# A change to a kernel

A Trainium2 kernel in raw Bass. Each change is traced through the code before it is run; then its result is given, and at the end why.

## The inputs

From the reference program:

~~~python
kernel_name = 'mk_lm_tower_d1_tok_ids1024_r4_81226e'
~~~

The reference program's inputs, by name, type and shape:

~~~text
x: int32 [32, 512]
L0_tok_weight: float32 [50257, 256]
L0_tok_keep_mask: float32 [50257, 1]
L0_attn_in_proj_w: float32 [768, 256]
L0_attn_conv_w: float32 [512, 1, 4]
L0_attn_conv_b: float32 [512]
L0_attn_x_proj_w: float32 [128, 512]
L0_attn_dt_proj_w: float32 [512, 512]
L0_attn_dt_proj_b: float32 [512]
L0_attn_A_log: float32 [512, 64]
L0_attn_D: float32 [512]
L0_attn_out_proj_w: float32 [256, 512]
L0_ffn_weight: float32 [256, 256]
L0_ffn_bias: float32 [256]
~~~

## The kernel

This version passes the check below.

~~~python
from contextlib import ExitStack
import math
import concourse.bass as bass
from concourse import mybir
F32 = mybir.dt.float32
F32R = mybir.dt.float32r
F8 = mybir.dt.float8e4
I32 = mybir.dt.int32
ALU = mybir.AluOpType
ACT = mybir.ActivationFunctionType
AX = mybir.AxisListType
P = 128
LN_EPS = 1e-5
DECAY = 0.9
BLOCK = 32
FP6_MAX = 7.5
SCALE_FLOOR = 1e-30
TO_F8 = 2.0 ** -6
NUDGE = 2.0 ** -20
def lm_tower_kernel(nc, x, table, in_wT, conv_w, conv_b, dt_wT, dt_b, out_wT, ffn_w, ffn_b, out):
    NSEQ, _, C = x.shape
    T = C * P
    D = table.shape[1] - 1
    DI = dt_wT.shape[0]
    TAPS = conv_w.shape[2]
    M = DI // P
    KD = D // P
    NB = D // BLOCK
    RING = 4
    assert T == 512 and KD == 2 and M == 4 and C == 4 and TAPS == 4 and NSEQ % RING == 0
    out_rows = out.rearrange("s (c p) d -> s p c d", p=P)
    with ExitStack() as ctx:
        def sb(name, shape, dt=F32):
            return ctx.enter_context(nc.sbuf_tensor(name, shape, dt))
        def psum(name, shape):
            return ctx.enter_context(nc.psum_tensor(name, shape, F32))
        def sem(name):
            return ctx.enter_context(nc.semaphore(name))
        in_hi, in_lo = sb("in_hi", [P, KD, DI + D], F32R), sb("in_lo", [P, KD, DI + D], F32R)
        dt_hi, dt_lo = sb("dt_hi", [P, M, DI], F32R), sb("dt_lo", [P, M, DI], F32R)
        ow_hi, ow_lo = sb("ow_hi", [P, M, D], F32R), sb("ow_lo", [P, M, D], F32R)
        ffn_hi, ffn_lo = sb("ffn_hi", [P, KD, D], F32R), sb("ffn_lo", [P, KD, D], F32R)
        bias_hi = sb("bias_hi", [2, D], F32R)
        bias_rows = sb("bias_rows", [2, D], F32R)
        bias_in = sb("bias_in", [2, D])
        minus_row1 = sb("minus_row1", [2, 1])
        ones2 = sb("ones2", [2, P], F32R)
        cw = sb("cw", [P, M, TAPS])
        cb = sb("cb", [P, M])
        dtb = sb("dtb", [P, M])
        gate_b = sb("gate_b", [P, M])
        ident = sb("ident", [P, P])
        decay = sb("decay", [P, T])
        neg_half = sb("neg_half", [P, C])
        ids = sb("ids", [P, 2, C], I32)
        rows = sb("rows", [P, RING, C, D + 1])
        h = rows[:, :, :, 0:D]
        n1 = sb("n1", [P, C, D])
        nT_hi, nT_lo = sb("nT_hi", [P, 2, KD, T], F32R), sb("nT_lo", [P, 2, KD, T], F32R)
        u = sb("u", [P, M, T])
        u_hi, u_lo = sb("u_hi", [P, M, T], F32R), sb("u_lo", [P, M, T], F32R)
        g = sb("g", [P, M, T])
        y = sb("y", [P, M, T])
        y_hi, y_lo = sb("y_hi", [P, M, T], F32R), sb("y_lo", [P, M, T], F32R)
        h2 = sb("h2", [P, 2, C, D])
        n2 = sb("n2", [P, C, D])
        q8 = sb("q8", [P, C * NB, BLOCK], F8)
        xd = sb("xd", [P, C, D])
        xT_hi, xT_lo = sb("xT_hi", [P, KD, T], F32R), sb("xT_lo", [P, KD, T], F32R)
        stats1, stats2 = sb("stats1", [P, C, 6]), sb("stats2", [P, C, 6])
        mv1, mv2 = sb("mv1", [P, C, 2]), sb("mv2", [P, C, 2])
        ve1, ve2 = sb("ve1", [P, C]), sb("ve2", [P, C])
        rstd1, rstd2 = sb("rstd1", [P, C]), sb("rstd2", [P, C])
        nmr1, nmr2 = sb("nmr1", [P, C]), sb("nmr2", [P, C])
        amax, bscale, brecip = sb("amax", [P, C * NB]), sb("bscale", [P, C * NB]), sb("brecip", [P, C * NB])
        in_stage = g[:].rearrange("p m t -> p (m t)")[:, 0:KD * (DI + D)].rearrange("p (k o) -> p k o", k=KD)
        dt_stage = y
        ow_stage = u[:].rearrange("p m t -> p (m t)")[:, 0:M * D].rearrange("p (k o) -> p k o", k=M)
        fw = h2[:, 0, 0:KD, :]
        fv = h2[:, 0, KD:2 * KD, :]
        fq_near = h2[:, 1, 0:KD, :]
        fq_low = h2[:, 1, KD:2 * KD, :]
        fmid = n2[:, 0:KD, :]
        fabove = n2[:, KD:2 * KD, :]
        fd = xd[:, 0:KD, :]
        psT = psum("psT", [P, KD, T])
        psU = psum("psU", [P, 2, T])
        psZ = psum("psZ", [P, 2, T])
        psO = psum("psO", [P, C, D])
        in_loaded, dt_loaded, ow_loaded, small_loaded, ffn_loaded = (
            sem(n) for n in ("in_loaded", "dt_loaded", "ow_loaded", "small_loaded", "ffn_loaded"))
        zeroed, ident_ready, const_ready = sem("zeroed"), sem("ident_ready"), sem("const_ready")
        in_hi_ready, in_lo_ready = sem("in_hi_ready"), sem("in_lo_ready")
        dt_hi_ready, dt_lo_ready = sem("dt_hi_ready"), sem("dt_lo_ready")
        ow_scaled, ow_hi_ready, ow_lo_ready = sem("ow_scaled"), sem("ow_hi_ready"), sem("ow_lo_ready")
        bias_hi_ready, bias_ready, gate_b_ready = sem("bias_hi_ready"), sem("bias_ready"), sem("gate_b_ready")
        ffn_step, ffn_t_psum, ffn_hi_ready, ffn_lo_ready = (
            sem(n) for n in ("ffn_step", "ffn_t_psum", "ffn_hi_ready", "ffn_lo_ready"))
        ids_loaded = [sem(f"ids_loaded{b}") for b in range(2)]
        gathered = [sem(f"gathered{b}") for b in range(RING)]
        stored = [sem(f"stored{b}") for b in range(2)]
        GATHERS = C * 16
        h_ready, bn1_done, aggr1_done, var1_ready, rstd1_ready, nmr1_ready, n1_ready, t1_psum = (
            sem(n) for n in ("h_ready", "bn1_done", "aggr1_done", "var1_ready", "rstd1_ready", "nmr1_ready",
                             "n1_ready", "t1_psum"))
        nT_hi_ready, nT_lo_ready = sem("nT_hi_ready"), sem("nT_lo_ready")
        u_psum = [sem(f"u_psum{m}") for m in range(M)]
        tap3_done = [sem(f"tap3_done{m}") for m in range(M)]
        tap2_done = [sem(f"tap2_done{m}") for m in range(M)]
        tap1_done = [sem(f"tap1_done{m}") for m in range(M)]
        u_ready = [sem(f"u_ready{m}") for m in range(M)]
        u_hi_ready = [sem(f"u_hi_ready{m}") for m in range(M)]
        u_lo_ready = [sem(f"u_lo_ready{m}") for m in range(M)]
        z_psum = [sem(f"z_psum{m}") for m in range(M)]
        tanh_ready = [sem(f"tanh_ready{m}") for m in range(M)]
        gated = [sem(f"gated{m}") for m in range(M)]
        y_ready = [sem(f"y_ready{m}") for m in range(M)]
        y_hi_ready = [sem(f"y_hi_ready{m}") for m in range(M)]
        y_lo_ready = [sem(f"y_lo_ready{m}") for m in range(M)]
        o_psum = [sem(f"o_psum{b}") for b in range(2)]
        h2_ready = [sem(f"h2_ready{b}") for b in range(2)]
        bn2_done, aggr2_done, var2_ready, rstd2_ready, nmr2_ready, n2_ready = (
            sem(n) for n in ("bn2_done", "aggr2_done", "var2_ready", "rstd2_ready", "nmr2_ready", "n2_ready"))
        amax_ready, bscale_ready, brecip_ready, q_ready, xd_ready, t2_psum = (
            sem(n) for n in ("amax_ready", "bscale_ready", "brecip_ready", "q_ready", "xd_ready", "t2_psum"))
        xT_hi_ready, xT_lo_ready = sem("xT_hi_ready"), sem("xT_lo_ready")
        f_psum, result_ready = sem("f_psum"), sem("result_ready")
        def f32(ap):
            return ap.bitcast(F32)
        def later(v):
            return not isinstance(v, int) or v > 0
        class Step:
            def __init__(self, s, r, turn):
                self.s, self.r, self.turn = s, r % RING, turn
                self.b, self.nb = r % 2, (r + 1) % 2
                known = isinstance(s, int)
                self.main = not known or 0 <= s < NSEQ
                self.back = not known or 0 <= s - 1 < NSEQ
                self.tail = not known or 0 <= s - 2 < NSEQ
                self.front = not known or s + 1 < NSEQ
                self.gather = not known or 0 <= s and s + 2 < NSEQ
            def ring(self, k):
                return (self.r + k) % RING, self.turn + (self.r + k) // RING + 1
            def pair(self, k):
                return 2 * self.turn + (self.r + k) // 2 + 1
        def steps(eng, step):
            first = 2
            for s in range(-1, first):
                step(Step(s, s % RING, s // RING))
            turns = (NSEQ - first - 2) // RING
            with eng.Fori(0, turns) as turn:
                for r in range(first, first + RING):
                    step(Step(RING * turn + r, r, turn + r // RING))
            for s in range(first + RING * turns, NSEQ + 2):
                step(Step(s, s % RING, s // RING))
        block = ctx.enter_context(nc.Block())
        @block.sync
        def _(sp):
            for b in range(2):
                sp.dma_start(ids[:, b, :], x[b]).then_inc(ids_loaded[b], 16)
            sp.dma_start(in_stage, in_wT.rearrange("(k p) o -> p k o", p=P)).then_inc(in_loaded, 16)
            sp.dma_start(cw[:], conv_w).then_inc(small_loaded, 16)
            sp.dma_start(cb[:], conv_b).then_inc(small_loaded, 16)
            sp.dma_start(dtb[:], dt_b).then_inc(small_loaded, 16)
            for r in range(2):
                sp.dma_start(bias_in[r:r + 1, :], ffn_b.rearrange("(a n) -> a n", a=1)).then_inc(small_loaded, 16)
            sp.dma_start(dt_stage[:], dt_wT.rearrange("(k p) o -> p k o", p=P)).then_inc(dt_loaded, 16)
            sp.dma_start(ow_stage, out_wT.rearrange("(k p) o -> p k o", p=P)).then_inc(ow_loaded, 16)
            sp.dma_start(fw, ffn_w.rearrange("(t p) k -> p t k", p=P)).then_inc(ffn_loaded, 16)
            def step(st):
                s = st.s
                if st.gather:
                    ring, turn = st.ring(0)
                    sp.wait_ge(gathered[ring], GATHERS * turn)
                    sp.dma_start(ids[:, st.b, :], x[s + 2]).then_inc(ids_loaded[st.b], 16)
                if st.tail:
                    sp.wait_ge(result_ready, s - 1)
                    sp.dma_start(out_rows[s - 2], h2[:, st.b]).then_inc(stored[st.b], 16)
            steps(sp, step)
            for b in range(2):
                sp.wait_ge(stored[b], 16 * (NSEQ // 2))
        @block.gpsimd
        def _(pool):
            pool.memset(ident[:], 0.0).then_inc(zeroed, 1)
            pool.memset(decay[:], DECAY).then_inc(const_ready, 1)
            pool.memset(neg_half[:], -0.5).then_inc(const_ready, 1)
            pool.memset(f32(ones2[:]), 1.0).then_inc(const_ready, 1)
            pool.wait_ge(zeroed, 1)
            pool.affine_select(out=ident[:], in_=ident[:], compare_op=ALU.not_equal, fill=1.0, base=0,
                               pattern=[[-1, P]], channel_multiplier=1).then_inc(ident_ready, 1)
            def gather(b, ring):
                for c in range(C):
                    at = bass.IndirectOffsetOnAxis(ap=ids[:, b, c:c + 1], axis=0)
                    pool.indirect_dma_start(out=rows[:, ring, c, :], out_offset=None, in_=table,
                                            in_offset=at).then_inc(gathered[ring], 16)
            for n in range(2):
                pool.wait_ge(ids_loaded[n], 16)
                gather(n, n)
            pool.wait_ge(const_ready, 3)
            def step(st):
                s = st.s
                if st.main:
                    for m in range(M):
                        pool.wait_ge(u_hi_ready[m], s + 1)
                        if m == 0 and later(s):
                            pool.wait_ge(z_psum[M - 1], s)
                        pool.tensor_tensor(u_lo[:, m, :], u[:, m, :], f32(u_hi[:, m, :]),
                                           ALU.subtract).then_inc(u_lo_ready[m], 1)
                if st.gather:
                    pool.wait_ge(ids_loaded[st.b], 16 * st.pair(2))
                    if later(s - 1):
                        pool.wait_ge(h2_ready[1], s - 1)
                if st.front:
                    pool.wait_ge(var1_ready, s + 2)
                    pool.tensor_tensor(rstd1[:], ve1[:], neg_half[:], ALU.pow).then_inc(rstd1_ready, 1)
                if st.back:
                    pool.wait_ge(var2_ready, s)
                    pool.tensor_tensor(rstd2[:], ve2[:], neg_half[:], ALU.pow).then_inc(rstd2_ready, 1)
                if st.gather:
                    gather(st.b, st.ring(2)[0])
                if st.main:
                    for m in range(M):
                        pool.wait_ge(y_hi_ready[m], s + 1)
                        if m == 0 and later(s):
                            pool.wait_ge(o_psum[1], s)
                        pool.tensor_tensor(y_lo[:, m, :], y[:, m, :], f32(y_hi[:, m, :]),
                                           ALU.subtract).then_inc(y_lo_ready[m], 1)
            steps(pool, step)
        @block.scalar
        def _(act):
            act.wait_ge(in_loaded, 16)
            act.activation(in_hi[:], in_stage, ACT.Copy).then_inc(in_hi_ready, 1)
            act.wait_ge(small_loaded, 80)
            act.activation(bias_hi[:], bias_in[:], ACT.Copy).then_inc(bias_hi_ready, 1)
            act.wait_ge(dt_loaded, 16)
            act.activation(dt_hi[:], dt_stage[:], ACT.Copy).then_inc(dt_hi_ready, 1)
            act.wait_ge(ow_scaled, 1)
            act.activation(ow_hi[:], ow_stage, ACT.Copy).then_inc(ow_hi_ready, 1)
            act.wait_ge(ffn_t_psum, 1)
            act.activation(ffn_hi[:], psU[:, :, 0:D], ACT.Copy).then_inc(ffn_hi_ready, 1)
            act.wait_ge(in_lo_ready, 1)
            act.wait_ge(dt_lo_ready, 1)
            act.wait_ge(ow_lo_ready, 1)
            act.wait_ge(ffn_lo_ready, 1)
            act.wait_ge(gate_b_ready, 1)
            def step(st):
                s, nb = st.s, st.nb
                def first_tap(m):
                    act.wait_ge(u_psum[m], s + 1)
                    if later(s):
                        act.wait_ge(gated[m], s)
                    act.activation(u[:, m, :], psU[:, m % 2, :], ACT.Identity, bias=cb[:, m:m + 1],
                                   scale=cw[:, m, TAPS - 1:TAPS]).then_inc(tap3_done[m], 1)
                def split_u(m):
                    act.wait_ge(u_ready[m], s + 1)
                    if m == 0 and later(s):
                        act.wait_ge(z_psum[M - 1], s)
                    act.activation(u_hi[:, m, :], u[:, m, :], ACT.Copy).then_inc(u_hi_ready[m], 1)
                def tanh(m):
                    act.wait_ge(z_psum[m], s + 1)
                    if later(s):
                        act.wait_ge(y_ready[m], s)
                    act.activation(g[:, m, :], psZ[:, m % 2, :], ACT.Tanh, bias=gate_b[:, m:m + 1],
                                   scale=0.5).then_inc(tanh_ready[m], 1)
                def split_y(m):
                    act.wait_ge(y_ready[m], s + 1)
                    if m == 0 and later(s):
                        act.wait_ge(o_psum[1], s)
                    act.activation(y_hi[:, m, :], y[:, m, :], ACT.Copy).then_inc(y_hi_ready[m], 1)
                def mask_rows():
                    ring, turn = st.ring(1)
                    act.wait_ge(gathered[ring], GATHERS * turn)
                    for c in range(C):
                        ins = act.activation(h[:, ring, c, :], h[:, ring, c, :], ACT.Copy,
                                             scale=rows[:, ring, c, D:D + 1])
                    ins.then_inc(h_ready, 1)
                def normalise1():
                    ring = st.ring(1)[0]
                    act.wait_ge(nmr1_ready, s + 2)
                    if later(s + 1):
                        act.wait_ge(t1_psum, s + 1)
                    for c in range(C):
                        ins = act.activation(n1[:, c, :], h[:, ring, c, :], ACT.Identity, bias=nmr1[:, c:c + 1],
                                             scale=rstd1[:, c:c + 1])
                    ins.then_inc(n1_ready, 1)
                def normalise2():
                    act.wait_ge(nmr2_ready, s)
                    if later(s - 1):
                        act.wait_ge(q_ready, s - 1)
                    for c in range(C):
                        ins = act.activation(n2[:, c, :], h2[:, nb, c, :], ACT.Identity, bias=nmr2[:, c:c + 1],
                                             scale=rstd2[:, c:c + 1])
                    ins.then_inc(n2_ready, 1)
                if st.main:
                    first_tap(0)
                    first_tap(1)
                    split_u(0)
                    split_u(1)
                    first_tap(2)
                    first_tap(3)
                if st.front:
                    mask_rows()
                if st.main:
                    split_u(2)
                    split_u(3)
                if st.front:
                    normalise1()
                if st.main:
                    tanh(0)
                if st.back:
                    normalise2()
                if st.main:
                    tanh(1)
                if st.front:
                    act.wait_ge(t1_psum, s + 2)
                    if later(s):
                        act.wait_ge(o_psum[1], s)
                    act.activation(nT_hi[:, nb], psT[:], ACT.Copy).then_inc(nT_hi_ready, 1)
                if st.main:
                    split_y(0)
                    tanh(2)
                    split_y(1)
                    tanh(3)
                if st.back:
                    act.wait_ge(t2_psum, s)
                    if later(s - 1):
                        act.wait_ge(f_psum, s - 1)
                    act.activation(xT_hi[:], psT[:], ACT.Copy).then_inc(xT_hi_ready, 1)
                if st.main:
                    split_y(2)
                    split_y(3)
            steps(act, step)
        @block.vector
        def _(dve):
            def blocks(ap):
                return ap.rearrange("p c (b k) -> p (c b) k", k=BLOCK)
            def spread(ap):
                return ap.unsqueeze(2).to_broadcast([P, ap.shape[1], BLOCK])
            dve.memset(minus_row1[:], -1.0).then_inc(ffn_step, 1)
            dve.wait_ge(ffn_step, 1)
            dve.memset(minus_row1[0:1, :], 0.0).then_inc(ffn_step, 1)
            dve.wait_ge(in_hi_ready, 1)
            dve.tensor_tensor(in_lo[:], in_stage, f32(in_hi[:]), ALU.subtract).then_inc(in_lo_ready, 1)
            dve.wait_ge(small_loaded, 80)
            dve.tensor_scalar(gate_b[:], dtb[:], 0.5, -0.5 * math.log(2.0), ALU.mult, ALU.add).then_inc(gate_b_ready, 1)
            dve.wait_ge(bias_hi_ready, 1)
            dve.wait_ge(ffn_step, 2)
            dve.scalar_tensor_tensor(bias_rows[:], f32(bias_hi[:]), minus_row1[:, 0:1], bias_in[:], ALU.mult,
                                     ALU.add).then_inc(bias_ready, 1)
            dve.wait_ge(ow_loaded, 16)
            dve.tensor_scalar(ow_stage, ow_stage, 0.25 * 0.1, None, ALU.mult).then_inc(ow_scaled, 1)
            dve.wait_ge(dt_hi_ready, 1)
            dve.tensor_tensor(dt_lo[:], dt_stage[:], f32(dt_hi[:]), ALU.subtract).then_inc(dt_lo_ready, 1)
            dve.wait_ge(ow_hi_ready, 1)
            dve.tensor_tensor(ow_lo[:], ow_stage, f32(ow_hi[:]), ALU.subtract).then_inc(ow_lo_ready, 1)
            nw = KD * NB
            dve.wait_ge(ffn_loaded, 16)
            dve.tensor_reduce(amax[:, 0:nw], blocks(fw), AX.X, ALU.max, apply_absolute_value=True).then_inc(ffn_step, 1)
            dve.wait_ge(ffn_step, 3)
            dve.tensor_scalar(bscale[:, 0:nw], amax[:, 0:nw], 1.0 / FP6_MAX, SCALE_FLOOR, ALU.mult,
                              ALU.max).then_inc(ffn_step, 1)
            dve.wait_ge(ffn_step, 4)
            dve.reciprocal(brecip[:, 0:nw], bscale[:, 0:nw]).then_inc(ffn_step, 1)
            dve.wait_ge(ffn_step, 5)
            dve.scalar_tensor_tensor(blocks(fv), blocks(fw), TO_F8, spread(brecip[:, 0:nw]), ALU.mult,
                                     ALU.mult).then_inc(ffn_step, 1)
            dve.wait_ge(ffn_step, 6)
            dve.tensor_copy(q8[:, 0:nw, :], blocks(fv), saturate=False).then_inc(ffn_step, 1)
            dve.wait_ge(ffn_step, 7)
            dve.tensor_copy(blocks(fq_near), q8[:, 0:nw, :]).then_inc(ffn_step, 1)
            dve.tensor_scalar(q8[:, nw:2 * nw, :], blocks(fv), -NUDGE * TO_F8, None, ALU.add, saturate=False).then_inc(ffn_step, 1)
            dve.wait_ge(ffn_step, 9)
            dve.tensor_copy(blocks(fq_low), q8[:, nw:2 * nw, :]).then_inc(ffn_step, 1)
            dve.wait_ge(ffn_step, 10)
            dve.tensor_tensor(fmid, fq_near, fq_low, ALU.add).then_inc(ffn_step, 1)
            dve.tensor_tensor(fd, fq_near, fq_low, ALU.subtract).then_inc(ffn_step, 1)
            dve.wait_ge(ffn_step, 12)
            dve.scalar_tensor_tensor(fabove, fv, 2.0, fmid, ALU.mult, ALU.is_gt).then_inc(ffn_step, 1)
            dve.wait_ge(ffn_step, 13)
            dve.tensor_tensor(fd, fd, fabove, ALU.mult).then_inc(ffn_step, 1)
            dve.wait_ge(ffn_step, 14)
            dve.tensor_tensor(fq_low, fq_low, fd, ALU.add).then_inc(ffn_step, 1)
            dve.wait_ge(ffn_step, 15)
            dve.scalar_tensor_tensor(blocks(fw), blocks(fq_low), 1.0 / TO_F8, spread(bscale[:, 0:nw]), ALU.mult,
                                     ALU.mult).then_inc(ffn_step, 1)
            dve.wait_ge(ffn_hi_ready, 1)
            dve.tensor_tensor(ffn_lo[:], psU[:, :, 0:D], f32(ffn_hi[:]), ALU.subtract).then_inc(ffn_lo_ready, 1)
            dve.wait_ge(const_ready, 3)
            def step(st):
                s, nb = st.s, st.nb
                def convolve(m0):
                    done = (tap3_done, tap2_done, tap1_done, u_ready)
                    for back in range(1, TAPS):
                        for m in (m0, m0 + 1):
                            dve.wait_ge(done[back - 1][m], s + 1)
                            dve.scalar_tensor_tensor(u[:, m, back:T], psU[:, m % 2, 0:T - back],
                                                     cw[:, m, TAPS - 1 - back:TAPS - back], u[:, m, back:T],
                                                     ALU.mult, ALU.add).then_inc(done[back][m], 1)
                def add_h(half):
                    dve.wait_ge(o_psum[half], s)
                    cs = slice(half * C // 2, (half + 1) * C // 2)
                    dve.tensor_tensor(h2[:, nb, cs, :], h[:, st.ring(-1)[0], cs, :], psO[:, cs, :],
                                      ALU.add).then_inc(h2_ready[half], 1)
                    dve.wait_ge(h2_ready[half], s)
                    for c in range(half * C // 2, (half + 1) * C // 2):
                        ins = dve.bn_stats(stats2[:, c, :], h2[:, nb, c, :])
                    if half == 1:
                        ins.then_inc(bn2_done, 1)
                def gate(m):
                    dve.wait_ge(tanh_ready[m], s + 1)
                    dve.scalar_tensor_tensor(g[:, m, :], g[:, m, :], 3.0, u[:, m, :], ALU.add,
                                             ALU.mult).then_inc(gated[m], 1)
                def scan(m):
                    dve.wait_ge(gated[m], s + 1)
                    if later(s):
                        dve.wait_ge(y_lo_ready[m], s)
                    dve.tensor_tensor_scan(y[:, m, :], decay[:], g[:, m, :], 0.0, ALU.mult,
                                           ALU.add).then_inc(y_ready[m], 1)
                if st.tail:
                    dve.wait_ge(xT_hi_ready, s - 1)
                    if later(s - 2):
                        dve.wait_ge(f_psum, s - 2)
                    dve.tensor_tensor(xT_lo[:], psT[:], f32(xT_hi[:]), ALU.subtract).then_inc(xT_lo_ready, 1)
                if st.main:
                    convolve(0)
                if st.tail:
                    dve.wait_ge(f_psum, s - 1)
                    dve.tensor_tensor(h2[:, st.b], h2[:, st.b], psO[:], ALU.add).then_inc(result_ready, 1)
                if st.main:
                    convolve(2)
                if st.front:
                    dve.wait_ge(h_ready, s + 2)
                    for c in range(C):
                        ins = dve.bn_stats(stats1[:, c, :], h[:, st.ring(1)[0], c, :])
                    ins.then_inc(bn1_done, 1)
                    dve.wait_ge(const_ready, 3)
                    dve.wait_ge(bn1_done, s + 2)
                    for c in range(C):
                        ins = dve.bn_aggr(mv1[:, c, :], stats1[:, c, :])
                    ins.then_inc(aggr1_done, 1)
                    dve.wait_ge(aggr1_done, s + 2)
                    dve.tensor_scalar(ve1[:], mv1[:, :, 1], LN_EPS, None, ALU.add).then_inc(var1_ready, 1)
                if st.back:
                    if later(s - 2):
                        dve.wait_ge(stored[nb], 16 * st.pair(-3))
                    add_h(0)
                if st.front:
                    dve.wait_ge(rstd1_ready, s + 2)
                    dve.scalar_tensor_tensor(nmr1[:], mv1[:, :, 0], -1.0, rstd1[:], ALU.mult,
                                             ALU.mult).then_inc(nmr1_ready, 1)
                if st.back:
                    add_h(1)
                    dve.wait_ge(const_ready, 3)
                    dve.wait_ge(bn2_done, s)
                    for c in range(C):
                        ins = dve.bn_aggr(mv2[:, c, :], stats2[:, c, :])
                    ins.then_inc(aggr2_done, 1)
                    dve.wait_ge(aggr2_done, s)
                    dve.tensor_scalar(ve2[:], mv2[:, :, 1], LN_EPS, None, ALU.add).then_inc(var2_ready, 1)
                if st.main:
                    gate(0)
                if st.back:
                    dve.wait_ge(rstd2_ready, s)
                    dve.scalar_tensor_tensor(nmr2[:], mv2[:, :, 0], -1.0, rstd2[:], ALU.mult,
                                             ALU.mult).then_inc(nmr2_ready, 1)
                if st.main:
                    scan(0)
                if st.back:
                    dve.wait_ge(n2_ready, s)
                    dve.tensor_reduce(amax[:], blocks(n2[:]), AX.X, ALU.max,
                                      apply_absolute_value=True).then_inc(amax_ready, 1)
                if st.main:
                    gate(1)
                if st.back:
                    dve.wait_ge(amax_ready, s)
                    dve.tensor_scalar(bscale[:], amax[:], 1.0 / FP6_MAX, SCALE_FLOOR, ALU.mult,
                                      ALU.max).then_inc(bscale_ready, 1)
                if st.main:
                    scan(1)
                if st.back:
                    if later(s - 1):
                        dve.wait_ge(t2_psum, s - 1)
                    dve.wait_ge(bscale_ready, s)
                    dve.reciprocal(brecip[:], bscale[:]).then_inc(brecip_ready, 1)
                if st.front:
                    dve.wait_ge(nT_hi_ready, s + 2)
                    if later(s):
                        dve.wait_ge(o_psum[1], s)
                    dve.tensor_tensor(nT_lo[:, nb], psT[:], f32(nT_hi[:, nb]), ALU.subtract).then_inc(nT_lo_ready, 1)
                if st.back:
                    dve.wait_ge(const_ready, 3)
                    dve.wait_ge(brecip_ready, s)
                    dve.scalar_tensor_tensor(q8[:], blocks(n2[:]), TO_F8, spread(brecip[:]), ALU.mult,
                                             ALU.mult, saturate=False).then_inc(q_ready, 1)
                if st.main:
                    gate(2)
                if st.back:
                    dve.wait_ge(const_ready, 3)
                    dve.wait_ge(q_ready, s)
                    dve.scalar_tensor_tensor(blocks(xd[:]), q8[:], 1.0 / TO_F8, spread(bscale[:]), ALU.mult,
                                             ALU.mult).then_inc(xd_ready, 1)
                if st.main:
                    scan(2)
                    gate(3)
                    scan(3)
            steps(dve, step)
        @block.tensor
        def _(pe):
            pe.wait_ge(ident_ready, 1)
            pe.wait_ge(ffn_step, 16)
            for t in range(KD):
                for k in range(KD):
                    ins = pe.transpose(psU[:, k, t * P:(t + 1) * P], fw[:, t, k * P:(k + 1) * P], ident[:])
            ins.then_inc(ffn_t_psum, 1)
            pe.wait_ge(in_lo_ready, 1)
            pe.wait_ge(dt_lo_ready, 1)
            pe.wait_ge(ow_lo_ready, 1)
            pe.wait_ge(ffn_lo_ready, 1)
            pe.wait_ge(bias_ready, 1)
            pe.wait_ge(const_ready, 3)
            def step(st):
                s, b, nb = st.s, st.b, st.nb
                def in_proj(m):
                    if m == 0:
                        pe.wait_ge(nT_hi_ready, s + 1)
                        pe.wait_ge(nT_lo_ready, s + 1)
                    if m >= 2:
                        pe.wait_ge(u_ready[m - 2], s + 1)
                    elif later(s):
                        pe.wait_ge(u_ready[m + 2], s)
                    o = slice(m * P, (m + 1) * P)
                    for k in range(KD):
                        pe.matmul(psU[:, m % 2, :], in_hi[:, k, o], nT_hi[:, b, k, :], start=(k == 0), stop=False)
                        pe.matmul(psU[:, m % 2, :], in_lo[:, k, o], nT_hi[:, b, k, :], start=False, stop=False)
                        ins = pe.matmul(psU[:, m % 2, :], in_hi[:, k, o], nT_lo[:, b, k, :], start=False,
                                        stop=(k == KD - 1))
                    ins.then_inc(u_psum[m], 1)
                def out_proj(c):
                    if c == 0 and later(s - 1):
                        pe.wait_ge(result_ready, s - 1)
                    t = slice(c * P, (c + 1) * P)
                    r = slice(DI, DI + D)
                    for k in range(KD):
                        pe.matmul(psO[:, c, :], nT_hi[:, nb, k, t], in_hi[:, k, r], start=(k == 0), stop=False)
                        pe.matmul(psO[:, c, :], nT_hi[:, nb, k, t], in_lo[:, k, r], start=False, stop=False)
                        pe.matmul(psO[:, c, :], nT_lo[:, nb, k, t], in_hi[:, k, r], start=False, stop=False)
                    for k in range(M):
                        if c == 0:
                            pe.wait_ge(y_hi_ready[k], s)
                            pe.wait_ge(y_lo_ready[k], s)
                        pe.matmul(psO[:, c, :], y_hi[:, k, t], ow_hi[:, k, :], start=False, stop=False)
                        pe.matmul(psO[:, c, :], y_hi[:, k, t], ow_lo[:, k, :], start=False, stop=False)
                        ins = pe.matmul(psO[:, c, :], y_lo[:, k, t], ow_hi[:, k, :], start=False, stop=(k == M - 1))
                    if c % 2 == 1:
                        ins.then_inc(o_psum[c // 2], 1)
                def dt_proj(m):
                    if m >= 2:
                        pe.wait_ge(tanh_ready[m - 2], s + 1)
                    elif later(s):
                        pe.wait_ge(tanh_ready[m + 2], s)
                    o = slice(m * P, (m + 1) * P)
                    for k in range(M):
                        if m == 0:
                            pe.wait_ge(u_hi_ready[k], s + 1)
                        pe.matmul(psZ[:, m % 2, :], dt_hi[:, k, o], u_hi[:, k, :], start=(k == 0), stop=False)
                        pe.matmul(psZ[:, m % 2, :], dt_lo[:, k, o], u_hi[:, k, :], start=False, stop=False)
                        if m == 0:
                            pe.wait_ge(u_lo_ready[k], s + 1)
                        ins = pe.matmul(psZ[:, m % 2, :], dt_hi[:, k, o], u_lo[:, k, :], start=False,
                                        stop=(k == M - 1))
                    ins.then_inc(z_psum[m], 1)
                def linear():
                    pe.wait_ge(xT_hi_ready, s - 1)
                    pe.wait_ge(xT_lo_ready, s - 1)
                    pe.wait_ge(h2_ready[1], s - 1)
                    for c in range(C):
                        t = slice(c * P, (c + 1) * P)
                        pe.matmul(psO[:, c, :], ones2[:], bias_rows[:], start=True, stop=False)
                        for k in range(KD):
                            pe.matmul(psO[:, c, :], xT_hi[:, k, t], ffn_hi[:, k, :], start=False, stop=False)
                            pe.matmul(psO[:, c, :], xT_hi[:, k, t], ffn_lo[:, k, :], start=False, stop=False)
                            ins = pe.matmul(psO[:, c, :], xT_lo[:, k, t], ffn_hi[:, k, :], start=False,
                                            stop=(k == KD - 1))
                    ins.then_inc(f_psum, 1)
                def to_channels(src, done):
                    for c in range(C):
                        for k in range(KD):
                            ins = pe.transpose(psT[:, k, c * P:(c + 1) * P], src[:, c, k * P:(k + 1) * P], ident[:])
                    ins.then_inc(done, 1)
                if st.main:
                    in_proj(0)
                    in_proj(1)
                if st.tail:
                    linear()
                if st.main:
                    in_proj(2)
                    in_proj(3)
                if st.back:
                    out_proj(0)
                    out_proj(1)
                    out_proj(2)
                    out_proj(3)
                if st.main:
                    dt_proj(0)
                    dt_proj(1)
                if st.front:
                    pe.wait_ge(n1_ready, s + 2)
                    if later(s - 1):
                        pe.wait_ge(xT_lo_ready, s - 1)
                    to_channels(n1, t1_psum)
                if st.main:
                    dt_proj(2)
                    dt_proj(3)
                if st.back:
                    pe.wait_ge(xd_ready, s)
                    if st.front:
                        pe.wait_ge(nT_lo_ready, s + 2)
                    to_channels(xd, t2_psum)
            steps(pe, step)
def kernel(**inputs):
    import numpy as np
    import concourse.bacc as bacc
    from concourse.bass_utils import run_bass_kernel_spmd
    nc = bacc.Bacc("TRN2", target_bir_lowering=False, num_devices=1)
    ids = np.asarray(inputs["x"])
    n_seq, n_tok = ids.shape
    def by_partition(a):
        a = np.asarray(a)
        return a.reshape(-1, P, *a.shape[1:]).swapaxes(0, 1)
    laid = {
        "x": ids.reshape(n_seq, n_tok // P, P).transpose(0, 2, 1),
        "table": np.concatenate([inputs["L0_tok_weight"], inputs["L0_tok_keep_mask"]], axis=1),
        "in_wT": np.asarray(inputs["L0_attn_in_proj_w"]).T,
        "conv_w": by_partition(np.asarray(inputs["L0_attn_conv_w"])[:, 0, :]),
        "conv_b": by_partition(inputs["L0_attn_conv_b"]),
        "dt_wT": np.asarray(inputs["L0_attn_dt_proj_w"]).T,
        "dt_b": by_partition(inputs["L0_attn_dt_proj_b"]),
        "out_wT": np.asarray(inputs["L0_attn_out_proj_w"]).T,
        "ffn_w": np.asarray(inputs["L0_ffn_weight"]),
        "ffn_b": np.asarray(inputs["L0_ffn_bias"]),
    }
    arrays, args = {}, []
    for name, a in laid.items():
        a = np.ascontiguousarray(a)
        arrays[name] = a
        args.append(nc.dram_tensor(name, a.shape, mybir.dt.from_np(a.dtype), kind="ExternalInput").ap())
    d_model = laid["ffn_w"].shape[0]
    args.append(nc.dram_tensor("out", (n_seq, n_tok, d_model), F32, kind="ExternalOutput").ap())
    lm_tower_kernel(nc, *args)
    r = run_bass_kernel_spmd(nc, [arrays], core_ids=[0])
    return r.results[0]["out"]
~~~

## The check

Each version is built for the chip and then run in the instruction-level simulator with its race detector on. The run must end, and the outputs must be finite and agree with the reference within bounds. A version can fail by a data race, a semaphore race, a deadlock, NaN or inf, wrong values, a read of memory that it has not written, or a refusal by the build. The simulator fills memory that was never written with NaN and refuses most reads of bytes that still belong to an earlier tile.

## Change 1, to the kernel above

~~~diff
--- before.py
+++ after.py
@@ -199,6 +199,14 @@
             pool.wait_ge(const_ready, 3)
             def step(st):
                 s = st.s
+                def split_y(m, s):
+                    pool.wait_ge(y_hi_ready[m], s + 1)
+                    if m == 0 and later(s):
+                        pool.wait_ge(o_psum[1], s)
+                    pool.tensor_tensor(y_lo[:, m, :], y[:, m, :], f32(y_hi[:, m, :]),
+                                       ALU.subtract).then_inc(y_lo_ready[m], 1)
+                if st.back:
+                    split_y(M - 1, s - 1)
                 if st.main:
                     for m in range(M):
                         pool.wait_ge(u_hi_ready[m], s + 1)
@@ -210,21 +218,17 @@
                     pool.wait_ge(ids_loaded[st.b], 16 * st.pair(2))
                     if later(s - 1):
                         pool.wait_ge(h2_ready[1], s - 1)
+                if st.back:
+                    pool.wait_ge(var2_ready, s)
+                    pool.tensor_tensor(rstd2[:], ve2[:], neg_half[:], ALU.pow).then_inc(rstd2_ready, 1)
                 if st.front:
                     pool.wait_ge(var1_ready, s + 2)
                     pool.tensor_tensor(rstd1[:], ve1[:], neg_half[:], ALU.pow).then_inc(rstd1_ready, 1)
-                if st.back:
-                    pool.wait_ge(var2_ready, s)
-                    pool.tensor_tensor(rstd2[:], ve2[:], neg_half[:], ALU.pow).then_inc(rstd2_ready, 1)
                 if st.gather:
                     gather(st.b, st.ring(2)[0])
                 if st.main:
-                    for m in range(M):
-                        pool.wait_ge(y_hi_ready[m], s + 1)
-                        if m == 0 and later(s):
-                            pool.wait_ge(o_psum[1], s)
-                        pool.tensor_tensor(y_lo[:, m, :], y[:, m, :], f32(y_hi[:, m, :]),
-                                           ALU.subtract).then_inc(y_lo_ready[m], 1)
+                    for m in range(M - 1):
+                        split_y(m, s)
             steps(pool, step)
         @block.scalar
         def _(act):
@@ -262,7 +266,7 @@
                         act.wait_ge(y_ready[m], s)
                     act.activation(g[:, m, :], psZ[:, m % 2, :], ACT.Tanh, bias=gate_b[:, m:m + 1],
                                    scale=0.5).then_inc(tanh_ready[m], 1)
-                def split_y(m):
+                def split_y(m, s=s):
                     act.wait_ge(y_ready[m], s + 1)
                     if m == 0 and later(s):
                         act.wait_ge(o_psum[1], s)
@@ -293,7 +297,16 @@
                     ins.then_inc(n2_ready, 1)
                 if st.main:
                     first_tap(0)
+                if st.back:
+                    split_y(M - 1, s - 1)
+                if st.main:
                     first_tap(1)
+                if st.tail:
+                    act.wait_ge(t2_psum, s - 1)
+                    if later(s - 2):
+                        act.wait_ge(f_psum, s - 2)
+                    act.activation(xT_hi[:], psT[:], ACT.Copy).then_inc(xT_hi_ready, 1)
+                if st.main:
                     split_u(0)
                     split_u(1)
                     first_tap(2)
@@ -303,32 +316,25 @@
                 if st.main:
                     split_u(2)
                     split_u(3)
+                    tanh(0)
+                if st.back:
+                    normalise2()
+                if st.main:
+                    tanh(1)
+                    split_y(0)
                 if st.front:
                     normalise1()
                 if st.main:
-                    tanh(0)
-                if st.back:
-                    normalise2()
-                if st.main:
-                    tanh(1)
+                    split_y(1)
+                    tanh(2)
                 if st.front:
                     act.wait_ge(t1_psum, s + 2)
                     if later(s):
                         act.wait_ge(o_psum[1], s)
                     act.activation(nT_hi[:, nb], psT[:], ACT.Copy).then_inc(nT_hi_ready, 1)
                 if st.main:
-                    split_y(0)
-                    tanh(2)
-                    split_y(1)
                     tanh(3)
-                if st.back:
-                    act.wait_ge(t2_psum, s)
-                    if later(s - 1):
-                        act.wait_ge(f_psum, s - 1)
-                    act.activation(xT_hi[:], psT[:], ACT.Copy).then_inc(xT_hi_ready, 1)
-                if st.main:
                     split_y(2)
-                    split_y(3)
             steps(act, step)
         @block.vector
         def _(dve):
@@ -388,10 +394,10 @@
             dve.wait_ge(const_ready, 3)
             def step(st):
                 s, nb = st.s, st.nb
-                def convolve(m0):
+                def convolve(*tiles):
                     done = (tap3_done, tap2_done, tap1_done, u_ready)
                     for back in range(1, TAPS):
-                        for m in (m0, m0 + 1):
+                        for m in tiles:
                             dve.wait_ge(done[back - 1][m], s + 1)
                             dve.scalar_tensor_tensor(u[:, m, back:T], psU[:, m % 2, 0:T - back],
                                                      cw[:, m, TAPS - 1 - back:TAPS - back], u[:, m, back:T],
@@ -416,23 +422,41 @@
                         dve.wait_ge(y_lo_ready[m], s)
                     dve.tensor_tensor_scan(y[:, m, :], decay[:], g[:, m, :], 0.0, ALU.mult,
                                            ALU.add).then_inc(y_ready[m], 1)
+                if st.main:
+                    convolve(0, 1)
+                if st.back:
+                    if later(s - 2):
+                        dve.wait_ge(stored[nb], 16 * st.pair(-3))
+                    add_h(0)
+                if st.main:
+                    convolve(2)
+                    convolve(3)
+                if st.back:
+                    add_h(1)
+                    dve.wait_ge(const_ready, 3)
+                    dve.wait_ge(bn2_done, s)
+                    for c in range(C):
+                        ins = dve.bn_aggr(mv2[:, c, :], stats2[:, c, :])
+                    ins.then_inc(aggr2_done, 1)
+                    dve.wait_ge(aggr2_done, s)
+                    dve.tensor_scalar(ve2[:], mv2[:, :, 1], LN_EPS, None, ALU.add).then_inc(var2_ready, 1)
                 if st.tail:
                     dve.wait_ge(xT_hi_ready, s - 1)
                     if later(s - 2):
                         dve.wait_ge(f_psum, s - 2)
                     dve.tensor_tensor(xT_lo[:], psT[:], f32(xT_hi[:]), ALU.subtract).then_inc(xT_lo_ready, 1)
-                if st.main:
-                    convolve(0)
-                if st.tail:
-                    dve.wait_ge(f_psum, s - 1)
-                    dve.tensor_tensor(h2[:, st.b], h2[:, st.b], psO[:], ALU.add).then_inc(result_ready, 1)
-                if st.main:
-                    convolve(2)
+                if st.back:
+                    dve.wait_ge(rstd2_ready, s)
+                    dve.scalar_tensor_tensor(nmr2[:], mv2[:, :, 0], -1.0, rstd2[:], ALU.mult,
+                                             ALU.mult).then_inc(nmr2_ready, 1)
                 if st.front:
                     dve.wait_ge(h_ready, s + 2)
                     for c in range(C):
                         ins = dve.bn_stats(stats1[:, c, :], h[:, st.ring(1)[0], c, :])
                     ins.then_inc(bn1_done, 1)
+                if st.main:
+                    gate(0)
+                if st.front:
                     dve.wait_ge(const_ready, 3)
                     dve.wait_ge(bn1_done, s + 2)
                     for c in range(C):
@@ -440,67 +464,52 @@
                     ins.then_inc(aggr1_done, 1)
                     dve.wait_ge(aggr1_done, s + 2)
                     dve.tensor_scalar(ve1[:], mv1[:, :, 1], LN_EPS, None, ALU.add).then_inc(var1_ready, 1)
-                if st.back:
-                    if later(s - 2):
-                        dve.wait_ge(stored[nb], 16 * st.pair(-3))
-                    add_h(0)
+                if st.main:
+                    scan(0)
+                if st.back:
+                    dve.wait_ge(n2_ready, s)
+                    dve.tensor_reduce(amax[:], blocks(n2[:]), AX.X, ALU.max,
+                                      apply_absolute_value=True).then_inc(amax_ready, 1)
                 if st.front:
                     dve.wait_ge(rstd1_ready, s + 2)
                     dve.scalar_tensor_tensor(nmr1[:], mv1[:, :, 0], -1.0, rstd1[:], ALU.mult,
                                              ALU.mult).then_inc(nmr1_ready, 1)
                 if st.back:
-                    add_h(1)
-                    dve.wait_ge(const_ready, 3)
-                    dve.wait_ge(bn2_done, s)
-                    for c in range(C):
-                        ins = dve.bn_aggr(mv2[:, c, :], stats2[:, c, :])
-                    ins.then_inc(aggr2_done, 1)
-                    dve.wait_ge(aggr2_done, s)
-                    dve.tensor_scalar(ve2[:], mv2[:, :, 1], LN_EPS, None, ALU.add).then_inc(var2_ready, 1)
-                if st.main:
-                    gate(0)
-                if st.back:
-                    dve.wait_ge(rstd2_ready, s)
-                    dve.scalar_tensor_tensor(nmr2[:], mv2[:, :, 0], -1.0, rstd2[:], ALU.mult,
-                                             ALU.mult).then_inc(nmr2_ready, 1)
-                if st.main:
-                    scan(0)
-                if st.back:
-                    dve.wait_ge(n2_ready, s)
-                    dve.tensor_reduce(amax[:], blocks(n2[:]), AX.X, ALU.max,
-                                      apply_absolute_value=True).then_inc(amax_ready, 1)
-                if st.main:
-                    gate(1)
-                if st.back:
                     dve.wait_ge(amax_ready, s)
                     dve.tensor_scalar(bscale[:], amax[:], 1.0 / FP6_MAX, SCALE_FLOOR, ALU.mult,
                                       ALU.max).then_inc(bscale_ready, 1)
                 if st.main:
-                    scan(1)
+                    gate(1)
                 if st.back:
                     if later(s - 1):
                         dve.wait_ge(t2_psum, s - 1)
                     dve.wait_ge(bscale_ready, s)
                     dve.reciprocal(brecip[:], bscale[:]).then_inc(brecip_ready, 1)
+                if st.main:
+                    scan(1)
+                if st.tail:
+                    dve.wait_ge(f_psum, s - 1)
+                    dve.tensor_tensor(h2[:, st.b], h2[:, st.b], psO[:], ALU.add).then_inc(result_ready, 1)
+                if st.back:
+                    dve.wait_ge(const_ready, 3)
+                    dve.wait_ge(brecip_ready, s)
+                    dve.scalar_tensor_tensor(q8[:], blocks(n2[:]), TO_F8, spread(brecip[:]), ALU.mult,
+                                             ALU.mult, saturate=False).then_inc(q_ready, 1)
+                if st.main:
+                    gate(2)
                 if st.front:
                     dve.wait_ge(nT_hi_ready, s + 2)
                     if later(s):
                         dve.wait_ge(o_psum[1], s)
                     dve.tensor_tensor(nT_lo[:, nb], psT[:], f32(nT_hi[:, nb]), ALU.subtract).then_inc(nT_lo_ready, 1)
-                if st.back:
-                    dve.wait_ge(const_ready, 3)
-                    dve.wait_ge(brecip_ready, s)
-                    dve.scalar_tensor_tensor(q8[:], blocks(n2[:]), TO_F8, spread(brecip[:]), ALU.mult,
-                                             ALU.mult, saturate=False).then_inc(q_ready, 1)
-                if st.main:
-                    gate(2)
+                if st.main:
+                    scan(2)
                 if st.back:
                     dve.wait_ge(const_ready, 3)
                     dve.wait_ge(q_ready, s)
                     dve.scalar_tensor_tensor(blocks(xd[:]), q8[:], 1.0 / TO_F8, spread(bscale[:]), ALU.mult,
                                              ALU.mult).then_inc(xd_ready, 1)
                 if st.main:
-                    scan(2)
                     gate(3)
                     scan(3)
             steps(dve, step)
@@ -572,7 +581,8 @@
                 def linear():
                     pe.wait_ge(xT_hi_ready, s - 1)
                     pe.wait_ge(xT_lo_ready, s - 1)
-                    pe.wait_ge(h2_ready[1], s - 1)
+                    if st.back:
+                        pe.wait_ge(h2_ready[1], s)
                     for c in range(C):
                         t = slice(c * P, (c + 1) * P)
                         pe.matmul(psO[:, c, :], ones2[:], bias_rows[:], start=True, stop=False)
@@ -591,31 +601,33 @@
                     in_proj(0)
                     in_proj(1)
                 if st.tail:
-                    linear()
+                    pe.wait_ge(xd_ready, s - 1)
+                    if st.main:
+                        pe.wait_ge(nT_lo_ready, s + 1)
+                    to_channels(xd, t2_psum)
+                if st.back:
+                    out_proj(0)
+                    out_proj(1)
                 if st.main:
                     in_proj(2)
                     in_proj(3)
                 if st.back:
-                    out_proj(0)
-                    out_proj(1)
                     out_proj(2)
                     out_proj(3)
                 if st.main:
                     dt_proj(0)
                     dt_proj(1)
+                if st.tail:
+                    linear()
+                if st.main:
+                    dt_proj(2)
                 if st.front:
                     pe.wait_ge(n1_ready, s + 2)
                     if later(s - 1):
                         pe.wait_ge(xT_lo_ready, s - 1)
                     to_channels(n1, t1_psum)
                 if st.main:
-                    dt_proj(2)
                     dt_proj(3)
-                if st.back:
-                    pe.wait_ge(xd_ready, s)
-                    if st.front:
-                        pe.wait_ge(nT_lo_ready, s + 2)
-                    to_channels(xd, t2_psum)
             steps(pe, step)
 def kernel(**inputs):
     import numpy as np
~~~

### Trace

1. Hunks in order.
- Pool: `y_lo[:, 3]` of item s-1 moves to the head of step s; the rstd2 pow goes before the rstd1 pow; the tail loop covers m = 0..2.
- ACT: `split_y(M - 1, s - 1)` moves after `first_tap(0)`. `xT_hi` moves from `back` to `tail`, with counts lowered by one. normalise1, tanh and split_y are reordered.
- DVE: `convolve` takes any tiles; `add_h`, the variance chains, `xT_lo`, the result add, `nT_lo` and `xd` are reordered.
- PE `linear`: the `h2_ready[1]` wait rises from s-1 to s, under `st.back`.
- PE order: `to_channels(xd)` becomes a tail action after `in_proj(1)`; `out_proj(0..1)` goes before `in_proj(2)`; `linear()` goes after `dt_proj(1)`; `to_channels(n1)` goes after `dt_proj(2)`.

2. Pool and ACT halves of y, tile 3. At step 1, Pool waits `y_hi_ready[3] >= 1`. ACT produces it after `first_tap(0)`, which needs `u_psum[0] >= 2` and `gated[0] >= 1`. PE gives the former in `in_proj(0)`, ahead of `out_proj(0)`, and DVE gave the latter in step 0. Could `y_hi[3]` of item s-1 overwrite data that PE still reads for item s-2? In step s-1, `split_y(0)` waited `o_psum[1] >= s-1`, which is item s-2 on both engines. `scan(3)` in step s waits `y_lo_ready[3] >= s`, and y_lo follows y_hi, so y is also protected. These close.

3. Swapped pow calls on Pool. DVE issues `var2_ready` before `var1_ready` in the new step, matching Pool's new order. In the first trip, s = -1, only front exists. rstd2 is overwritten after `var2_ready >= s`, and DVE passed `n2_ready >= s-1` in the step before, so normalise2's previous read is finished. rstd1 is covered by DVE's earlier `nT_hi_ready` wait, which lies downstream of normalise1. No cycle arises here.

4. psT. Its writers are `to_channels(n1)` for item s+1 and `to_channels(xd)` for item s-2.
- At s = 2, the xd transpose waits `xd_ready >= 1` and `nT_lo_ready >= 3`. The latter is item 2's nT_lo from step 1, which itself followed nT_hi, so both readers are finished.
- The n1 transpose in step 2 waits `xT_lo_ready >= 1`, so item 0's transposed xd has been read.
- At s = NSEQ there is no main and no nT_lo wait. The previous psT contents are item NSEQ-3, and `linear()` at step NSEQ-1 waited `xT_lo_ready >= NSEQ-2`.

psT closes on those lines. The xd buffer is safe because DVE waits `t2_psum >= s-1` before reciprocal, ahead of the new xd.

5. psO. With D = 256, each c takes 1 KiB, giving two banks. Its writers are `out_proj` (item s-1) and `linear` (item s-2). The readers are `add_h` and the result add. For the new order, linear must follow add_h of item s-1, and the new `pe.wait_ge(h2_ready[1], s)` says so. The opposite direction is out_proj after a result add. That line, outside every hunk, still reads:

`if c == 0 and later(s - 1): pe.wait_ge(result_ready, s - 1)`

What value can `result_ready` have when PE reaches it? Its only increment is the DVE result add under `if st.tail:`, after `dve.wait_ge(f_psum, s - 1)`. Item 0's add runs at s = 2 and brings the count to 1, so at step s that add brings it to s-1. The count demanded is thus that of the current step's add, which needs the current step's linear.

6. Running the first trips by hand.
- Step -1: only front; PE transposes n1 of item 0.
- Step 0: main and front, with back and tail absent. `o_psum`, `f_psum` and `result_ready` are all 0.
- Step 1: back is present (item 0). `later(0)` is False, so out_proj has no result wait. It waits y_hi and y_lo counts of 1, which step 2 of this trace supplies, and `o_psum[0..1]` become 1. DVE runs convolve(0, 1), add_h(0), convolve(2), convolve(3), add_h(1). PE order out 0,1, in 2,3, out 2,3 serves that. tail needs s-2 >= 0, so there is no linear and no result. `f_psum` = 0, `result_ready` = 0.
- Step 2: PE runs in_proj(0), in_proj(1) and the xd transpose, whose waits are met from step 1. It then enters `out_proj(0)`: `later(1)` is True, or s is symbolic inside Fori and `later` returns True as well. The wait is `result_ready >= 1` while the count is 0.

7. Can another party release that wait? `linear()` for item 0 is issued on PE only after out_proj(0..3), in_proj(2..3) and dt_proj(0..1). PE's own sequencer is stopped at the wait. DVE in step 2 finishes convolve(0, 1) and stops in `add_h(0)` at `o_psum[0] >= 2`, which only out_proj(1) can raise. Its result add lies further on and waits `f_psum >= 1`, which is 0. ACT does xT_hi and the first splits and stops at `first_tap(2)` on `u_psum[2] >= 3`, which PE never issues. Pool stops at `u_hi_ready[2]`. SP waits `result_ready >= 1` for the store. Every engine is held behind PE.

8. Was the old order free of this? There linear ran between in_proj(1) and in_proj(2), before out_proj, so count s-1 was reachable. The wait fitted that order and the move of `linear()` breaks it. The assertion `NSEQ % RING == 0` gives at least four sequences, so step 2 exists with back and tail, whether unrolled or the first loop trip.

9. Does anything fail before step 2?
- Split convolve calls: each link waits `done[back - 1][m]`, and `in_proj(m)` waits `u_ready` of the tile that shares the bank.
- Step 0 and 1 circularity: dt_proj(2) needs tanh(0), and n1's transpose needs normalise1, which comes after split_y(0) and so after scan(0). DVE does scan(0) and nmr1 before gate(1), while gate(2) needs tanh(2), placed before nT_hi on ACT. dt_proj(3) needs tanh(1), already done. No loop.
- `nT_hi[:, nb]` is overwritten after `o_psum[1] >= s`.
- New operands have the same shapes and engines as before, with no new Pool access to PSUM.

10. Weighing. The stop at step 2 is certain on any schedule: PE waits for a result whose producer needs a linear queued behind that wait. No race, unwritten read or illegal operand was found earlier. The forecast is a deadlock in the third sequence step, with `out_proj(0)` on `result_ready >= 1` as the root.

Verdict before the run: it deadlocks (chance of passing: 2 in 100).

### Result

The version deadlocked.

~~~text
DeadlockException: Deadlock detected!
simulate(): machine quiescent with 31 timeline(s) still parked — deadlock:
  core 0 I-1284: parked on SemWait { wait: SyncWait { sync_type: semaphore, id: 192, ant_name: Some("o_psum0"), wait_mode: sem_ge_reg, wait_value: None, wait_reg: Some("DVE_tmp_1281") }, receive_overhead_ns: 7 }
  core 0 I-2265: parked on SemWait { wait: SyncWait { sync_type: semaphore, id: 211, ant_name: Some("result_ready"), wait_mode: sem_ge_reg, wait_value: None, wait_reg: Some("PE_tmp_2252") }, receive_overhead_ns: 29 }
[cut]
~~~

## Trying a fix

Steps 5 to 7 found this. I-2265, `result_ready` through `PE_tmp_2252`, is the wait in `out_proj(0)`; I-1284, `o_psum0` through `DVE_tmp_1281`, is the wait in `add_h(0)`. The repair must demand only the previous step's add, count s-2; the moved `linear()` can stay.

~~~diff
--- before.py
+++ after.py
@@ -546,6 +546,6 @@
                     ins.then_inc(u_psum[m], 1)
                 def out_proj(c):
-                    if c == 0 and later(s - 1):
-                        pe.wait_ge(result_ready, s - 1)
+                    if c == 0 and later(s - 2):
+                        pe.wait_ge(result_ready, s - 2)
                     t = slice(c * P, (c + 1) * P)
                     r = slice(DI, DI + D)
~~~

At step 2 the count is 0, so `out_proj(0)` proceeds; later it waits for step s-1's add, the last reader of `psO`. `linear()` still follows `add_h` through `h2_ready[1] >= s`. At NSEQ+1, `xT_lo_ready` follows the preceding result add on DVE. A hand walk of the remaining waits finds no cycle. The risk is a hidden race in the many reordered lines or the drain steps. Chance of passing: 90 in 100.

The patched version passed the check.

The patched version passed, which confirms that the lowered count releases PE and that the other reordered lines satisfied the check; it was not run on a chip. The patch cures the fault, adds no order beyond what `psO` needs and keeps all the moves. The try's "must demand only the previous step's add, count s-2" is too strict: from step 2 on, PE already waits for `xd_ready >= s - 1` ahead of `out_proj(0)`, and DVE writes that `xd` after the previous step's add, so this wait orders it as well.

## Why change 1 failed

The rule comes from the code: an engine cannot pass a wait whose only producer depends on work queued behind it on that same engine. Before the change the same line was safe, because `linear()` ran ahead of `out_proj(0)` on PE and let the current step's add finish.

A chip would hang too: the Trainium skill's page "Debugging Trainium Hangs" lists an unsatisfiable set of semaphore waits as a cause. The failing version was not run on hardware.

The trace in hindsight. Steps 5 to 7 decided it, and they hold: the awaited count is reached only in the current step, behind work queued after the wait. The register waits in the message settle step 8's "whether unrolled or the first loop trip": the parked waits sit in the loop. The deadlock did not test the closures on `psT`, y and the pow order in the later steps; the patched version ran through those steps and agrees with them in the simulator.

To carry over. When a block of instructions moves on one engine, recount every wait between its old and new place: find in which step each awaited count is reached, and whether its producer now depends on the moved block.
